# A change to a kernel

A Trainium2 kernel in raw Bass. Each change is traced through the code before it is run; then its result is given, and at the end why.

## The inputs

From the reference program:

~~~python
kernel_name = 'mk_decoder_postln_d1_seqx_r8_5c6ec9'
~~~

The reference program's inputs, by name, type and shape:

~~~text
x: float32 [16, 64, 256]
ctx_1024: float32 [16, 64, 128]
L0_attn_Wq: float32 [256, 256]
L0_attn_Wk: float32 [256, 256]
L0_attn_Wv: float32 [256, 256]
L0_attn_Wo: float32 [256, 256]
L0_attn_Wbeta: float32 [256, 16]
L0_attn_ln_w: float32 [16, 16]
L0_attn_ln_b: float32 [16, 16]
L0_attn_Wg1: float32 [256, 16]
L0_attn_Wg2: float32 [16, 256]
L0_attn_norm_w: float32 [256]
L0_xattn_Wq: float32 [256, 2048]
L0_xattn_Wk: float32 [128, 2048]
L0_xattn_Wv: float32 [128, 2048]
L0_xattn_Wo: float32 [2048, 256]
L0_xattn_gq: float32 [128]
L0_xattn_gk: float32 [128]
L0_ffn_w_gate_up: float32 [1408, 256]
L0_ffn_w_down: float32 [256, 704]
~~~

## The kernel

This version passes the check below. Parts that the changes do not touch are left out, as marked.

~~~python
from contextlib import ExitStack
import concourse.bass as bass
from concourse import mybir
F32 = mybir.dt.float32
BF16 = mybir.dt.bfloat16
ALU = mybir.AluOpType
ACT = mybir.ActivationFunctionType
AX = mybir.AxisListType
P = 128
B, T, D = 16, 64, 256
H, DH, C = 16, 16, 16
NCH = T // C
KT = D // P
XH, XD, CD = 16, 128, 128
FF = 704
NT = B * T // P
CW = KT * B * C
G = KT * B
NW1 = 2 * FF // P
NK2 = (FF + P - 1) // P
FFL = FF - (NK2 - 1) * P
FP = FF // 2
# ... lines 23 to 28 stand in the diff
    with stack:
        slab_words = 53200
        stack.enter_context(nc.sbuf_tensor("slab", [P, slab_words], F32))
        base = nc.sbuf_base - slab_words * 4
        cursor = [0]
        at_of = {}
        def place(name, words, dtype=F32, parts=P, over=None):
            n = words if dtype == F32 else words * 2
            if over:
                at_of[name] = at_of[over]
                return nc.alloc_sbuf_tensor_at(name, [parts, n], dtype, offset=base + at_of[over] * 4)
            at_of[name] = cursor[0]
            t = nc.alloc_sbuf_tensor_at(name, [parts, n], dtype, offset=base + cursor[0] * 4)
            cursor[0] += (words + 7) // 8 * 8
            assert cursor[0] <= slab_words, (name, cursor[0])
            return t
        ident = place("ident", P)
        ident_b = place("ident_b", P // 2, BF16)
        ones = place("ones", P)
        mask_h = place("mask_h", 32)
        tri = place("tri", C)
        eps_t = place("eps_t", 8)
        mhalf = place("mhalf", 16)
        gqs = place("gqs", 8)
        gks = place("gks", 8)
        ctx2 = place("ctx2", B * CD)
        mvo = place("mvo", XH * D)
# ... lines 56 to 60 left out
        ogt = place("ogt", KT * B * T)
        kt_at = cursor[0]
        kt = place("kt", XH * B * T)
        after_kt = cursor[0]
        cursor[0] = kt_at
        w1n = place("w1n", NW1 * D)
        w1q = place("w1q", NW1 * D // 2, BF16)
        w2n = place("w2n", KT * FF)
        xwv = place("xwv", XH * XD)
        xwo = place("xwo", XH * D)
# ... lines 71 to 79 stand in the diff
        kq = place("kq", NCH * G * 2 * C)
        xn = place("xn", NT * D, over="kq")
        xwk = place("xwk", XH * XD)
        ctxt = place("ctxt", B * T)
        kraw = place("kraw", XH * XD)
        kss = place("kss", XH)
        krs = place("krs", XH)
        junk = place("junk", 2 * P, BF16)
        qbR = place("qbR", NCH * CW)
        sgR = place("sgR", NCH * CW)
        negeta = place("negeta", NCH * G)
        wR, bR, w2R, nwR = (place(n, KT * 32) for n in ("wR", "bR", "w2R", "nwR"))
        chain_at = cursor[0]
        kR = place("kR", NCH * CW)
        xt = place("xt", KT * B * T, over="kraw")
        tmp1 = place("tmp1", NCH * CW, over="ogt")
# ... lines 96 to 98 left out
        wg1 = place("wg1", KT * DH)
        wg2 = place("wg2", D, parts=DH)
        g1t = place("g1t", B * T, parts=DH)
        ss = place("ss", NCH * G)
        sd = place("sd", NCH * G)
        xwvt = place("xwvt", XH * CD, over="kraw")
        diag = place("diag", NW1 * P)
        w2q = place("w2q", KT * FF // 2, BF16)
        prelim_end = cursor[0]
        cursor[0] = chain_at
        khR, xc, sq, xh, gw = (place(n, CW) for n in ("khR", "xc", "sq", "xh", "gw"))
        gx = place("gx", CW, over="sq")
        dd = place("dd", CW, over="khR")
        uR = place("uR", CW, over="sq")
# ... lines 113 to 125 stand in the diff
        qraw_ss = place("qss", XH)
        qjunk = place("qjunk", BANK)
        qtok = place("qtok", 2 * BANK)
        qt = place("qt", XH * P)
        rq = place("rq", XH)
        mx = place("mx", XH)
        sm = place("sm", XH)
        rsm = place("rsm", XH)
        pr = place("pr", 2 * XH * T)
        pt = place("pt", XH * T)
        cxp = place("cxp", XH * P)
# ... lines 137 to 156 left out
        ps = stack.enter_context(nc.psum_tensor("ps", [P, 8 * BANK], F32))
        def bank(n, w=BANK, at=0):
            return ps[:, n * BANK + at:n * BANK + at + w]
        sems = {}
        def sem(name):
            if name not in sems:
                sems[name] = stack.enter_context(nc.semaphore(name))
            return sems[name]
        def groups(ap, w):
            return ap.rearrange("p (g w) -> p g w", w=w)
        def spread(ap, n, w):
            return ap.rearrange("p (g o) -> p g o", o=1).broadcast_to([P, n, w])
        def per_feature(ap):
            return ap.rearrange("p (a o w) -> p a o w", o=1, w=32).broadcast_to([P, KT, B // 2, 32])
        def chunk4(ap):
            return ap.rearrange("p (a b w) -> p a b w", a=KT, w=32)
        def block_of(ap):
# ... lines 174 to 179 stand in the diff
            jobs.append((kind, key, by))
        for n in range(4):
            job("xt", n, by="act" if n < 2 else "dve")
        for kind, by in (("k", "dve"), ("q", "act"), ("v", "dve"), ("beta", "act")):
            for hh in range(KT):
                for half in range(2):
                    job(kind, hh, half, by=by)
# ... lines 187 to 191 left out
        for n in range(2):
            job("ctxt", n, by="act")
# ... lines 194 to 204 left out
        index_of = {(k, key): n for n, (k, key, _) in enumerate(jobs)}
# ... lines 206 to 209 left out
        for i in range(-1, NT + 2):
            if 0 <= i - 1 < NT:
                turns += [("cp", i - 1, n, "act") for n in range(4)]
            if 0 <= i - 2 < NT:
                turns += [("xqt", i - 2, 0, "act")] + [("gu", i - 2, n, "dve") for n in range(4)]
            if 0 <= i + 1 < NT:
                turns += [("wo", i + 1, 0, "dve")]
            if 0 <= i - 1 < NT:
                turns += [("y", i - 1, 0, "dve")]
            if 0 <= i - 2 < NT:
                turns += [("hqt", i - 2, 0, "act"), ("down", i - 2, 0, "dve")]
            if 0 <= i + 1 < NT:
                turns += [("x1t", i + 1, 0, "act")]
        turn_of = {t[:3]: n for n, t in enumerate(turns)}
        def turn_emptied(kind, i, n=0):
            at = turn_of[(kind, i, n)]
            by = turns[at][3]
            return sem("turn_" + by), sum(1 for t in turns[:at + 1] if t[3] == by)
        tps = []
        for i in range(NT + 1):
            if i >= 1:
                tps += [("pt", i - 1, 0), ("pt", i - 1, 1)]
# ... lines 232 to 237 stand in the diff
            def load(dst, src, name):
                sp.dma_start(dst, src).then_inc(sem("ld_" + name), 16)
            def load_x():
# ... lines 241 to 246 left out
                load(t[:, :].rearrange("p (k n) -> p k n", k=KT), w.rearrange("(k p) n -> p k n", p=P), name)
            load(wg2[:, :], Wg2, "wg")
            load(w1n[:, :].rearrange("p (k n) -> p k n", n=D), w1_in.rearrange("(k p) n -> p k n", p=P), "w1")
# ... lines 250 to 256 stand in the diff
            load(xwq[:, :].rearrange("p (k n) -> p k n", k=KT), XWq.rearrange("(k p) n -> p k n", p=P), "xwq")
            o = out.rearrange("b t d -> (b t) d")
            for i in range(NT):
                sp.wait_ge(sem("x3_ready"), i + 1)
                sp.dma_start(o[i * P:(i + 1) * P, :], x3[:, (i % 2) * D:(i % 2 + 1) * D]).then_inc(sem("stored%d" % (i % 2)), 16)
            sp.wait_ge(sem("stored0"), 16 * (NT // 2))
            sp.wait_ge(sem("stored1"), 16 * (NT // 2))
        @block.tensor
        def _(pe):
            mm = nc.tensor.matmul
            def wait(pair):
                pe.wait_ge(*pair)
            def open_job(kind, *key):
                n = index_of[(kind, key)]
# ... lines 271 to 273 left out
            def done(ins):
                ins.then_inc(sem("job_done"), 1)
            pe.wait_ge(sem("consts"), 3)
            for n in range(4):
# ... lines 278 to 281 left out
                for t in range(4):
                    i = half * 4 + t
                    last = nc.tensor.transpose(bank(bk, P, t * P), xn[:, i * D + kt_ * P:i * D + (kt_ + 1) * P], ident[:, :])
                done(last)
# ... lines 286 to 334 left out
            for n in range(3):
                bk = open_job("s1", n)
                w = min(BANK, NW1 * P - n * BANK)
                last = mm(bank(bk, w), ones[:, :], diag[:, n * BANK:n * BANK + w], start=True, stop=True)
                done(last)
# ... lines 340 to 342 left out
            done(mm(bank(bk, D), ones[:, :], diag[:, 0:D], start=True, stop=True))
            pe.wait_ge(sem("w1q_ready"), 1)
            for n in range(4):
                k, part = n // 2, n % 2
                bk = open_job("w1t", n)
                o = bank(bk).bitcast(BF16)
                lo, hi = (0, 6) if part == 0 else (6, NW1)
                for t in range(lo, hi):
                    last = nc.tensor.transpose(o[:, (t - lo) * P:(t - lo + 1) * P], w1q[:, t * D + k * P:t * D + (k + 1) * P], ident_b[:, :])
                done(last)
            pe.wait_ge(sem("w2q_ready"), 1)
            for n in range(2):
                bk = open_job("w2t", n)
                o = bank(bk).bitcast(BF16)
                for t in range(3):
                    k = n * 3 + t
                    w = P if k < NK2 - 1 else FFL
                    for r in range(KT):
# ... lines 361 to 436 stand in the diff
                    wait(turn_emptied(*turns[at - 2][:3]))
                return 6 + at % 2
            def turn_done(ins):
                ins.then_inc(sem("turn_done"), 1)
            def q_quarter(i, qn):
                n = 4 * i + qn
                if qn == 0:
# ... lines 444 to 448 left out
                for k in range(KT):
                    last = mm(bank(n % 2), x1t[:, (i % 2) * D + k * P:(i % 2) * D + (k + 1) * P],
                              xwq[:, k * XH * XD + qn * BANK:k * XH * XD + (qn + 1) * BANK], start=k == 0, stop=k == KT - 1)
# ... lines 452 to 457 left out
            def q_transpose(i, n):
                pe.wait_ge(sem("q_evac"), 4 * i + n + 1)
                bk = open_tp("qt", i, n)
                for t in range(4):
                    last = nc.tensor.transpose(bank(bk, P, t * P), qtok[:, (n % 2) * BANK + t * P:(n % 2) * BANK + (t + 1) * P], ident[:, :])
                last.then_inc(sem("tp_done"), 1)
            def p_transpose(i):
                pe.wait_ge(sem("p_ready"), i + 1)
                for n in range(2):
                    bk = open_tp("pt", i, n)
                    for t in range(4):
                        col = (i % 2) * XH * T + (n * 4 + t) * P
# ... lines 470 to 503 left out
            def gate_up(i):
                wait(turn_emptied("xqt", i))
                for n in range(4):
                    bk = open_turn("gu", i, n)
                    col = (n % 2) * FF + (n // 2) * FP
# ... lines 509 to 512 left out
            def ffn_down(i):
# ... lines 514 to 522 left out
                for k in range(NK2):
                    w = P if k < NK2 - 1 else FFL
                    last = mm(bank(bk, D), hqt[0:w, k * P:(k + 1) * P], w2t[0:w, k * D:(k + 1) * D], start=k == 0, stop=k == NK2 - 1)
                turn_done(last)
            def ttt_out(i):
                bk = open_turn("wo", i)
                for k in range(KT):
                    last = mm(bank(bk, D), ogt[:, k * B * T + i * P:k * B * T + (i + 1) * P], wo[:, k * D:(k + 1) * D],
                              start=k == 0, stop=k == KT - 1)
                turn_done(last)
            def x1_transpose(i):
                pe.wait_ge(sem("x1_ready"), i + 1)
                bk = open_turn("x1t", i)
                for k in range(KT):
                    last = nc.tensor.transpose(bank(bk, P, k * P), xn[:, i * D + k * P:i * D + (k + 1) * P], ident[:, :])
                turn_done(last)
            pe.wait_ge(sem("ttt_done"), 1)
            pe.wait_ge(sem("ld_wo"), 16)
            pe.wait_ge(sem("kt_ready"), 4 * NT)
            for i in range(-1, NT + 2):
                cur, prev, last2, nxt = 0 <= i < NT, 0 <= i - 1 < NT, 0 <= i - 2 < NT, 0 <= i + 1 < NT
                if cur:
                    q_quarter(i, 0)
                    q_quarter(i, 1)
                if prev:
# ... lines 548 to 578 left out
        def _(act):
            A = nc.scalar.activation
# ... lines 581 to 613 left out
            A(sd[:, :], ss[:, :], ACT.Sqrt, bias=eps_t[:, 0:1], scale=1.0).then_inc(sem("k_root"), 1)
# ... lines 615 to 625 left out
            for hh in range(KT):
                for half in range(2):
                    bk = job_at("gate", hh, half)
                    emptied(A(chunk_halves(tmp1, hh, half), bank(bk).rearrange("p (c w) -> p c w", c=2), ACT.Sigmoid))
            for n in range(2):
                bk = job_at("ctxt", n)
                emptied(A(ctxt[:, n * BANK:(n + 1) * BANK], bank(bk), ACT.Copy))
            for n in range(4):
                bk = job_at("xwvt", n)
                emptied(A(xwvt[:, n * BANK:(n + 1) * BANK], bank(bk), ACT.Copy))
            for n in range(8):
                bk = job_at("mvo", n)
                emptied(A(mvo[:, n * BANK:(n + 1) * BANK], bank(bk), ACT.Copy))
            for n in range(3):
                bk = job_at("s1", n)
                w = min(BANK, NW1 * P - n * BANK)
                emptied(A(s1[:, n * BANK:n * BANK + w], bank(bk, w), ACT.Copy))
            bk = job_at("s2", 0)
            emptied(A(s2[:, :], bank(bk, D), ACT.Copy))
            for n in range(4):
                bk = job_at("w1t", n)
                k, part = n // 2, n % 2
                lo, hi = (0, 6) if part == 0 else (6, NW1)
                emptied(A(w1t[:, (k * NW1 + lo) * P:(k * NW1 + hi) * P], bank(bk).bitcast(BF16)[:, 0:(hi - lo) * P], ACT.Copy))
            bk = job_at("w2t", 0)
            emptied(A(w2t[:, 0:3 * D], bank(bk).bitcast(BF16)[:, 0:3 * D], ACT.Copy))
            bk = job_at("w2t", 1)
# ... lines 653 to 703 stand in the diff
                return 6 + at % 2
            def freed(ins):
                ins.then_inc(sem("turn_act"), 1)
            def q_quarter(i, qn):
                n = 4 * i + qn
# ... lines 709 to 711 left out
                if n >= 2:
                    j, m = (i, qn - 2) if qn >= 2 else (i - 1, qn + 2)
                    act.wait_ge(sem("tp_done"), tp_of[("qt", j, m)] + 1)
                if qn == 0 and i >= 1:
                    act.wait_ge(sem("rq_ready"), i)
                for t in range(4):
                    h = qn * 4 + t
                    A(qjunk[:, t * P:(t + 1) * P], bank(n % 2, P, t * P), ACT.Square, accum_out=qraw_ss[:, h:h + 1])
                A(qtok[:, (n % 2) * BANK:(n % 2 + 1) * BANK], bank(n % 2), ACT.Copy).then_inc(sem("q_evac"), 1)
            def tp_out(kind, i, n):
                at = tp_of[(kind, i, n)]
                act.wait_ge(sem("tp_done"), at + 1)
                if kind == "qt":
                    if n == 0 and i >= 1:
                        act.wait_ge(sem("sc_done"), i)
                    ins = A(qt[:, n * BANK:(n + 1) * BANK], bank(2 + at % 2), ACT.Copy, scale=gqs[:, 0:1])
                else:
                    ins = A(pt[:, n * BANK:(n + 1) * BANK], bank(2 + at % 2), ACT.Copy)
# ... lines 730 to 737 left out
            def exp_p(i):
                act.wait_ge(sem("z_ready"), i + 1)
                z = pr[:, (i % 2) * XH * T:(i % 2 + 1) * XH * T]
                A(z, z, ACT.Exp, scale=XD ** -0.5).then_inc(sem("e_ready"), 1)
# ... lines 742 to 788 left out
        def _(dve):
            V = nc.vector
            steps = [0]
            def step(ins):
                steps[0] += 1
                ins.then_inc(sem("dve_step"), 1)
                dve.wait_ge(sem("dve_step"), steps[0])
# ... lines 796 to 802 left out
            V.tensor_copy(wbrep[:, :].rearrange("p (g e) -> p g e", e=DH), spread(wbeta[:, :], KT * H, DH)).then_inc(sem("wbrep_ready"), 1)
# ... lines 804 to 811 left out
            V.tensor_reduce(mask_h[:, :], kb[:, 0:P].rearrange("p (j w) -> p w j", w=32), AX.X, ALU.add).then_inc(sem("masks"), 1)
            V.tensor_reduce(tri[:, :], kb[:, P:2 * P].rearrange("p (j w) -> p w j", w=C), AX.X, ALU.add).then_inc(sem("masks"), 1)
# ... lines 814 to 820 left out
            V.tensor_reduce(ss[:, :], groups(tmp1[:, :], DH), AX.X, ALU.add).then_inc(sem("k_sumsq"), 1)
# ... lines 822 to 828 left out
            V.tensor_tensor(groups(kR[:, :], DH), groups(kR[:, :], DH), spread(ss[:, :], NCH * G, DH), ALU.mult)\
# ... lines 830 to 837 left out
            step(V.tensor_scalar(negeta[:, :].rearrange("p (g o) -> p g o", o=1), groups(sgR[:, :], DH)[:, :, 0:1], -2.0, None, ALU.mult))
            dve.wait_ge(sem("prep_act"), emptied_by(index_of[("gate", (1, 1))])[1])
            V.transpose(sgR[:, :], tmp1[:, :]).then_inc(sem("g_rows"), 1)
            for name, src, n, w, q in (("w1", w1n, NW1, D, w1q), ("w2", w2n, KT, FF, w2q)):
                dve.wait_ge(sem("ld_" + name), 16)
                step(V.tensor_reduce(ss[:, 0:n], groups(src[:, 0:n * w], w), AX.X, ALU.max, apply_absolute_value=True))
                if name == "w2":
                    dve.wait_ge(sem("diag_ready"), 1)
                step(V.tensor_scalar(sd[:, 0:n], ss[:, 0:n], 1.0 / 127.0, Q_EPS, ALU.mult, ALU.max))
# ... lines 847 to 864 stand in the diff
                if c == 0:
                    dve.wait_ge(sem("p_rows"), 1)
                    step(V.tensor_reduce(m1[:, :], groups(pR[:, own], DH), AX.X, ALU.add))
                    step(V.tensor_scalar(rn[:, :], ne, TTT_EPS ** -0.5, None, ALU.mult))
                    step(V.scalar_tensor_tensor(out=groups(dd[:, :], DH), in0=spread(m1[:, :], G, DH), scalar=-1.0 / DH,
# ... lines 870 to 882 stand in the diff
                    step(V.tensor_tensor(groups(xh[:, :], DH), groups(xc[:, :], DH), spread(rs[:, :], G, DH), ALU.mult))
                    step(V.tensor_tensor(chunk4(gw[:, :]), chunk4(xh[:, :]), per_feature(w2R[:, :]), ALU.mult))
                    step(V.tensor_tensor(gw[:, :], gw[:, :], pR[:, own], ALU.add))
                    step(V.tensor_tensor(gx[:, :], gw[:, :], xh[:, :], ALU.mult))
                    V.tensor_reduce(m1[:, :], groups(gw[:, :], DH), AX.X, ALU.add)
                    step(V.tensor_reduce(m2[:, :], groups(gx[:, :], DH), AX.X, ALU.add))
                    V.tensor_tensor(rn[:, :], rs[:, :], ne, ALU.mult)
                    step(V.scalar_tensor_tensor(out=groups(dd[:, :], DH), in0=spread(m1[:, :], G, DH), scalar=-1.0 / DH,
                                                in1=groups(gw[:, :], DH), op0=ALU.mult, op1=ALU.add))
                    step(V.tensor_tensor(groups(gx[:, :], DH), groups(xh[:, :], DH), spread(m2[:, :], G, DH), ALU.mult))
# ... lines 893 to 927 stand in the diff
                dve.wait_ge(sem("og_final"), c + 1)
                o = ogt[:, :].rearrange("p (a b c s) -> p c a b s", a=KT, b=B, c=NCH)[:, c]
                ins = V.transpose(o, oR[:, :])
                ins.then_inc(sem("o_feat"), 1)
            kb_rows(0)
            a_masked(0)
            for c in range(NCH):
# ... lines 935 to 948 stand in the diff
            V.tensor_copy(junk[:, 0:1], ors[:, 0:1]).then_inc(sem("ttt_done"), 1)
            def turn(kind, i, n=0):
                at = turn_of[(kind, i, n)]
                dve.wait_ge(sem("turn_done"), at + 1)
                return 6 + at % 2
            def freed(ins, kind, i, n=0):
                ins.then_inc(sem("turn_dve"), 1)
                dve.wait_ge(*turn_emptied(kind, i, n))
# ... lines 957 to 963 left out
            def quantise(dst, src, scale_to):
                step(V.tensor_reduce(am[:, 0:1], src, AX.X, ALU.max, apply_absolute_value=True))
                step(V.tensor_scalar(scale_to, am[:, 0:1], 1.0 / 127.0, Q_EPS, ALU.mult, ALU.max))
                step(V.reciprocal(inv[:, 0:1], scale_to))
                step(V.tensor_scalar(dst[0], src, inv[:, 0:1], ROUND, ALU.mult, ALU.add))
                return V.tensor_scalar(dst[1], dst[0], ROUND, None, ALU.subtract)
            dve.wait_ge(sem("ld_x"), 64)
            for i in range(-1, NT + 2):
                cur, prev, last2, nxt = 0 <= i < NT, 0 <= i - 1 < NT, 0 <= i - 2 < NT, 0 <= i + 1 < NT
                if cur:
                    z = pr[:, (i % 2) * XH * T:(i % 2 + 1) * XH * T]
                    s = ps[:, 4 * BANK:6 * BANK]
# ... lines 976 to 979 left out
                    V.tensor_tensor(groups(z, T), groups(s, T), spread(mx[:, :], XH, T), ALU.subtract).then_inc(sem("s_read"), 1)
# ... lines 981 to 1024 left out
        def _(pool):
            GP = nc.gpsimd
            steps = [0]
            def step(ins):
                steps[0] += 1
                ins.then_inc(sem("pool_step"), 1)
                pool.wait_ge(sem("pool_step"), steps[0])
# ... lines 1032 to 1050 left out
            GP.memset(junk[:, 0:1], 0.0).then_inc(sem("mask_parts"), 1)
            pool.wait_ge(sem("ld_vec"), 16 * 12)
            GP.tensor_tensor(w2R[:, :], wR[:, :], wR[:, :], ALU.mult).then_inc(sem("consts"), 1)
            def k_blocks(c):
                if c >= 1:
                    pool.wait_ge(sem("a_done"), c)
                    pool.wait_ge(sem("kbr_ready"), c)
# ... lines 1058 to 1062 left out
            for c in range(NCH):
                own = slice(c * CW, (c + 1) * CW)
                if c == 0:
                    pool.wait_ge(sem("prep_dve"), sum(1 for j in jobs if j[2] == "dve"))
                step(GP.tensor_tensor(pR[:, own], kR[:, own], pR[:, own], ALU.subtract))
                step(GP.tensor_tensor(chunk4(pR[:, own]), chunk4(pR[:, own]), per_feature(bR[:, :]), ALU.add))
                ins = GP.tensor_tensor(chunk4(pR[:, own]), chunk4(pR[:, own]), per_feature(wR[:, :]), ALU.mult)
                if c == NCH - 1:
# ... lines 1071 to 1074 left out
            GP.tensor_tensor(groups(w1n[:, :], D), groups(w1n[:, :], D), spread(ss[:, 64:64 + NW1], NW1, D), ALU.mult)\
                .then_inc(sem("w1_scaled"), 1)
            idb = ident[:, :].rearrange("p (o w) -> p o w", o=1)
            GP.tensor_tensor(groups(diag[:, :], P), idb.broadcast_to([P, NW1, P]), spread(sd[:, 0:NW1], NW1, P), ALU.mult)\
                .then_inc(sem("diag_ready"), 1)
            pool.wait_ge(sem("w2_scale"), 1)
            GP.tensor_tensor(groups(w2n[:, :], FF), groups(w2n[:, :], FF), spread(ss[:, 64:64 + KT], KT, FF), ALU.mult)\
                .then_inc(sem("w2_scaled"), 1)
            pool.wait_ge(sem("job_done"), index_of[("s1", (2,))] + 1)
            GP.tensor_tensor(groups(diag[:, 0:D], P), idb.broadcast_to([P, KT, P]), spread(sd[:, 0:KT], KT, P), ALU.mult)\
                .then_inc(sem("diag_ready"), 1)
            pool.wait_ge(sem("q_rows"), 1)
# ... lines 1087 to 1097 stand in the diff
                pool.wait_ge(sem("ors_ready"), 2 * c + 1)
                if c == 0:
                    pool.wait_ge(sem("g_rows"), 1)
                step(GP.tensor_tensor(groups(oR[:, :], DH), groups(oxc[:, :], DH), spread(ors[:, :], G, DH), ALU.mult))
                step(GP.tensor_tensor(chunk4(oR[:, :]), chunk4(oR[:, :]), per_feature(wR[:, :]), ALU.mult))
                step(GP.tensor_tensor(oR[:, :], oR[:, :], qbR[:, own], ALU.add))
                GP.tensor_tensor(oR[:, :], oR[:, :], sgR[:, own], ALU.mult).then_inc(sem("og_ready"), 1)
            def out_scaled(c):
                pool.wait_ge(sem("ors_ready"), 2 * c + 2)
# ... lines 1107 to 1118 stand in the diff
            out_scaled(NCH - 1)
            norms = [0]
            def inverse_root():
                norms[0] += 1
                pool.wait_ge(sem("var_ready"), norms[0])
                step(GP.tensor_scalar(rstd[:, 1:2], mv[:, 1:2], LN_EPS, None, ALU.add))
                GP.tensor_tensor(rstd[:, 0:1], rstd[:, 1:2], mhalf[:, 0:1], ALU.pow).then_inc(sem("rstd_ready"), 1)
            pool.wait_ge(sem("ttt_done"), 1)
            for i in range(-1, NT + 2):
                cur, prev, last2, nxt = 0 <= i < NT, 0 <= i - 1 < NT, 0 <= i - 2 < NT, 0 <= i + 1 < NT
                if cur:
                    z = pr[:, (i % 2) * XH * T:(i % 2 + 1) * XH * T]
                    pool.wait_ge(sem("q_evac"), 4 * i + 4)
                    step(GP.tensor_scalar(rq[:, :], qraw_ss[:, :], 1.0 / XD, RMS_EPS, ALU.mult, ALU.add))
                    GP.tensor_tensor(rq[:, :], rq[:, :], mhalf[:, :], ALU.pow).then_inc(sem("rq_ready"), 1)
                    pool.wait_ge(sem("rq_ready"), i + 1)
                    pool.wait_ge(sem("s_read"), i + 1)
                    GP.tensor_tensor(groups(z, T), groups(z, T), spread(rq[:, :], XH, T), ALU.mult).then_inc(sem("z_ready"), 1)
                    pool.wait_ge(sem("rsm_ready"), i + 1)
                    GP.tensor_tensor(groups(z, T), groups(z, T), spread(rsm[:, :], XH, T), ALU.mult).then_inc(sem("p_ready"), 1)
# ... lines 1139 to 1145 left out
def kernel(**inputs):
# ... lines 1147 to 1152 left out
    for name in _INS:
        a = _np.ascontiguousarray(inputs[name])
        arrays[f"in_{name}_dram"] = a
        args.append(nc.dram_tensor(f"in_{name}_dram", a.shape, _mybir.dt.from_np(a.dtype), kind="ExternalInput").ap())
    for i, (shape, dtype) in enumerate(_OUTS):
        dt = _mybir.dt.from_np(_np.dtype(dtype))
        args.append(nc.dram_tensor(f"out_{i}_dram", shape, dt, kind="ExternalOutput").ap())
# ... lines 1160 to 1163 left out
~~~

## The check

Each version is built for the chip and then run in the instruction-level simulator with its race detector on. The run must end, and the outputs must be finite and agree with the reference within bounds. A version can fail by a data race, a semaphore race, a deadlock, NaN or inf, wrong values, a read of memory that it has not written, or a refusal by the build. The simulator fills memory that was never written with NaN and refuses most reads of bytes that still belong to an earlier tile.

## Change 1, to the kernel above

~~~diff
--- before.py
+++ after.py
@@ -23,6 +23,9 @@
 ROUND = 12582912.0
 TTT_EPS, RMS_EPS, LN_EPS, Q_EPS = 1e-6, 1e-5, 1e-5, 1e-8
 BANK = 512
+GW = 2 * C + 32
+KEY_BANKS, KEY_LAG = 3, 3
+NKU = 4 * NT
 def decoder_block(nc, x, ctx_in, Wq, Wk, Wv, Wo, Wbeta, ln_w, ln_b, Wg1, Wg2, norm_w,
                   XWq, XWk, XWv, XWo, gq, gk, w1_in, w2_in, out):
     stack = ExitStack()
@@ -71,9 +74,7 @@
         assert cursor[0] <= kt_at + 6 * XH * P
         cursor[0] = kt_at + 6 * XH * P
         pR = place("pR", NCH * CW)
-        at2 = place("at2", 2 * CW)
-        oxc = place("oxc", CW)
-        osq = place("osq", CW)
+        ak = place("ak", G * (C + 32))
         assert cursor[0] <= after_kt
         cursor[0] = after_kt
         ttt_at = cursor[0]
@@ -113,13 +114,13 @@
         uT = place("uT", CW, over="xc")
         ubt = place("ubt", 2 * CW, over="xh")
         ub = place("ub", 2 * CW)
-        st2 = place("st2", 2 * 2 * CW)
+        st = place("st", 2 * CW)
+        sup = place("sup", CW)
         m1, m2, vs, sdc, rs, rn = (place(n, G) for n in ("m1", "m2", "vs", "sdc", "rs", "rn"))
-        oR = place("oR", CW)
+        qhR, oxc, osq, oR = (place(n, CW) for n in ("qhR", "oxc", "osq", "oR"))
         om, ovs, osd, ors = (place(n, G) for n in ("om", "ovs", "osd", "ors"))
         cursor[0] = max(cursor[0], prelim_end)
         kb = place("kb", 2 * CW)
-        kbr = place("kbr", 2 * CW)
         cursor[0] = ttt_at + NT * D
         xwq = place("xwq", KT * XH * XD)
         x1t = place("x1t", 2 * KT * P)
@@ -174,6 +175,7 @@
             n = ap.shape[1]
             return ap.rearrange("p g (o s) -> p g o s", o=1).broadcast_to([P, n, 2, C])
         mask4 = mask_h[:, :].rearrange("p (o h s) -> p o h s", o=1, h=2).broadcast_to([P, G, 2, C])
+        mask_half = mask_h[:, :].rearrange("p (o h s) -> p o h s", o=1, h=2).broadcast_to([P, B, 2, C])
         kq_g = kq[:, :].rearrange("p (g t s) -> p t g s", t=2, s=C)
         jobs = []
         def job(kind, *key, by):
@@ -232,6 +234,13 @@
             if i < NT:
                 tps += [("qt", i, n) for n in range(4)]
         tp_of = {t: n for n, t in enumerate(tps)}
+        key_turns = []
+        for n in range(NKU + KEY_LAG):
+            if n < NKU:
+                key_turns.append(("project", n))
+            if n >= KEY_LAG:
+                key_turns.append(("transpose", n - KEY_LAG))
+        key_of = {t: n for n, t in enumerate(key_turns)}
         block = stack.enter_context(nc.Block())
         @block.sync
         def _(sp):
@@ -250,7 +259,7 @@
             load(w2n[:, :].rearrange("p (k n) -> p k n", n=FF), w2_in.rearrange("(k p) n -> p k n", p=P), "w2")
             load(xwo[:, :].rearrange("p (h n) -> p h n", n=D), XWo.rearrange("(h p) n -> p h n", p=XD), "xwo")
             load(wo[:, :].rearrange("p (k n) -> p k n", k=KT), Wo.rearrange("(k p) n -> p k n", p=P), "wo")
-            sp.wait_ge(sem("qh_done"), NCH)
+            sp.wait_ge(sem("mg_done"), 2 * NCH)
             load_x()
             sp.wait_ge(sem("ttt_done"), 1)
             sp.wait_ge(sem("kt_ready"), NT * 4)
@@ -361,76 +370,75 @@
                         last = nc.tensor.transpose(o[0:w, (t * KT + r) * P:(t * KT + r + 1) * P],
                                                    w2q[:, r * FF + k * P:r * FF + k * P + w], ident_b[:, :])
                 done(last)
-            def k_project(i):
-                for qn in range(4):
-                    n = 4 * i + qn
-                    if n >= 1:
-                        pe.wait_ge(sem("k_evac"), n)
-                    mm(bank(6), ctxt[:, i * P:(i + 1) * P], xwk[:, qn * BANK:(qn + 1) * BANK], start=True, stop=True)\
-                        .then_inc(sem("k_done"), 1)
-            def k_transpose(i):
-                pe.wait_ge(sem("k_scaled"), i + 1)
-                for n in range(4):
-                    m = 4 * i + n
-                    if m >= 1:
-                        pe.wait_ge(sem("kt_ready"), m)
+            def key_bank(kind, n):
+                at = key_of[(kind, n)]
+                if at >= KEY_BANKS:
+                    pe.wait_ge(sem("key_emptied"), at - KEY_BANKS + 1)
+                return 5 + at % KEY_BANKS
+            def key_unit(n):
+                if n < NKU:
+                    i, qn = n // 4, n % 4
+                    bk = key_bank("project", n)
+                    mm(bank(bk), ctxt[:, i * P:(i + 1) * P], xwk[:, qn * BANK:(qn + 1) * BANK], start=True, stop=True)\
+                        .then_inc(sem("key_done"), 1)
+                m = n - KEY_LAG
+                if m >= 0:
+                    bk = key_bank("transpose", m)
+                    pe.wait_ge(sem("k_scaled"), m + 1)
                     for t in range(4):
-                        h = n * 4 + t
-                        last = nc.tensor.transpose(bank(7, P, t * P), kraw[:, h * XD:(h + 1) * XD], ident[:, :])
-                    last.then_inc(sem("kt_done"), 1)
-            def tiles():
-                for g in range(G):
+                        h = m % 4 * 4 + t
+                        last = nc.tensor.transpose(bank(bk, P, t * P), kraw[:, h * XD:(h + 1) * XD], ident[:, :])
+                    last.then_inc(sem("key_done"), 1)
+            def tiles(h):
+                for g in range(h * B, (h + 1) * B):
                     for j in range(4):
                         yield g, j, slice(32 * j, 32 * j + 32)
             def scores_ttt(c):
                 pe.wait_ge(sem("kb_ready"), c + 1)
-                for g, j, part in tiles():
-                    col = ((c * G + g) * 2 + 1) * C
-                    last = mm(ps[part, 4 * BANK + g * C:4 * BANK + (g + 1) * C], kb[part, g * 32:(g + 1) * 32],
-                              kq[part, col:col + C], start=True, stop=True)
+                if c >= 1:
+                    pe.wait_ge(sem("at_ready"), c)
+                for h in range(KT):
+                    for g, j, part in tiles(h):
+                        col = ((c * G + g) * 2 + 1) * C
+                        last = mm(ps[part, 4 * BANK + g * C:4 * BANK + (g + 1) * C], kb[part, g * 32:(g + 1) * 32],
+                                  kq[part, col:col + C], start=True, stop=True)
                 last.then_inc(sem("a_done"), 1)
-            def state_products(c):
-                pe.wait_ge(sem("s_ready"), c)
-                if c >= 2:
-                    pe.wait_ge(sem("qh_read"), c - 1)
-                for g, j, part in tiles():
-                    at = (c % 2) * 2 * BANK + g * 32
+            def state_products(c, h):
+                pe.wait_ge(sem("s_ready"), 2 * (c - 1) + h + 1)
+                for g, j, part in tiles(h):
                     col = (c * G + g) * 2 * C
-                    last = mm(ps[part, at:at + 32], st2[part, (c % 2) * 2 * CW + g * 32:(c % 2) * 2 * CW + (g + 1) * 32],
-                              kq[part, col:col + 32], start=g % B == 0, stop=False, skip_group_check=True)
+                    last = mm(ps[part, g * GW:g * GW + 2 * C], st[part, g * 32:(g + 1) * 32],
+                              kq[part, col:col + 2 * C], start=g % (BANK // GW) == 0, stop=False, skip_group_check=True)
                 last.then_inc(sem("kh_done"), 1)
-            def own_terms(c):
+            def own_terms(c, h):
                 pe.wait_ge(sem("at_ready"), c + 1)
-                for g, j, part in tiles():
-                    at = (c % 2) * 2 * BANK + g * 32 + C
-                    last = mm(ps[part, at:at + C], ub[part, g * 32:(g + 1) * 32],
-                              at2[part, (c % 2) * CW + g * C:(c % 2) * CW + (g + 1) * C],
-                              start=c == 0 and g % B == 0, stop=True, skip_group_check=True)
-                last.then_inc(sem("qh_done"), 1)
-            def state_update(c):
                 pe.wait_ge(sem("kbr_ready"), c + 1)
-                pe.wait_ge(sem("at_ready"), c + 1)
-                for g, j, part in tiles():
-                    at = 4 * BANK + g * 32
-                    last = mm(ps[part, at:at + 32], kbr[part, g * 32:(g + 1) * 32], ub[part, g * 32:(g + 1) * 32],
-                              start=True, stop=True)
-                last.then_inc(sem("st_done"), 1)
+                pe.wait_ge(sem("ub_ready"), 2 * c + h + 1)
+                w = C + 32 if c < NCH - 1 else C
+                for g, j, part in tiles(h):
+                    last = mm(ps[part, g * GW + C:g * GW + C + w], ub[part, g * 32:(g + 1) * 32],
+                              ak[part, g * (C + 32):g * (C + 32) + w],
+                              start=c == 0 and g % (BANK // GW) == 0, stop=True, skip_group_check=True)
+                last.then_inc(sem("mg_done"), 1)
             for by in ("act", "dve"):
                 pe.wait_ge(sem("prep_" + by), sum(1 for j in jobs if j[2] == by))
             scores_ttt(0)
             for c in range(NCH):
-                if c > 0:
-                    k_transpose(2 * c - 1)
-                k_project(2 * c)
-                pe.wait_ge(sem("ub_ready"), c + 1)
+                for k in range(2):
+                    key_unit(8 * c + k)
                 if c < NCH - 1:
-                    state_update(c)
-                    state_products(c + 1)
                     scores_ttt(c + 1)
-                own_terms(c)
-                k_transpose(2 * c)
-                k_project(2 * c + 1)
-            k_transpose(NT - 1)
+                for k in range(2, 5):
+                    key_unit(8 * c + k)
+                own_terms(c, 0)
+                own_terms(c, 1)
+                for k in range(5, 8):
+                    key_unit(8 * c + k)
+                if c < NCH - 1:
+                    state_products(c + 1, 0)
+                    state_products(c + 1, 1)
+            for k in range(KEY_LAG):
+                key_unit(NKU + k)
             def open_turn(kind, i, n=0):
                 at = turn_of[(kind, i, n)]
                 if at >= 2:
@@ -653,51 +661,45 @@
             A(w2t[:, 3 * D:5 * D], bank(bk).bitcast(BF16)[:, 0:2 * D], ACT.Copy)
             emptied(A(w2t[0:FFL, 5 * D:6 * D], bank(bk)[0:FFL, :].bitcast(BF16)[:, 2 * D:3 * D], ACT.Copy))
             act.wait_ge(sem("ld_gain"), 32)
-            def k_quarter(i, qn):
-                act.wait_ge(sem("k_done"), 4 * i + qn + 1)
-                if 4 * i + qn >= 1:
-                    act.wait_ge(sem("k_evac"), 4 * i + qn)
-                if qn == 0 and i >= 1:
-                    act.wait_ge(sem("kt_done"), 4 * i)
-                for t in range(4):
-                    h = qn * 4 + t
-                    A(junk[:, t * P:(t + 1) * P], bank(6, P, t * P), ACT.Square, accum_out=kss[:, h:h + 1])
-                A(kraw[:, qn * BANK:(qn + 1) * BANK], bank(6), ACT.Copy).then_inc(sem("k_evac"), 1)
-            def k_out(i):
-                for n in range(4):
-                    act.wait_ge(sem("kt_done"), 4 * i + n + 1)
-                    A(kt[:, (4 * i + n) * BANK:(4 * i + n + 1) * BANK], bank(7), ACT.Copy, scale=gks[:, 0:1])\
-                        .then_inc(sem("kt_ready"), 1)
-            def o_square(c):
-                act.wait_ge(sem("oxc_ready"), c + 1)
-                A(osq[:, :], oxc[:, :], ACT.Square).then_inc(sem("osq_ready"), 1)
-                act.wait_ge(sem("ovs_ready"), 2 * c + 1)
-                A(osd[:, :], ovs[:, :], ACT.Sqrt, bias=eps_t[:, 0:1], scale=1.0 / DH).then_inc(sem("osd_ready"), 1)
-            def o_square2(c):
-                act.wait_ge(sem("og_ready"), c + 1)
-                A(osq[:, :], oR[:, :], ACT.Square).then_inc(sem("osq_ready"), 1)
-                act.wait_ge(sem("ovs_ready"), 2 * c + 2)
-                A(osd[:, :], ovs[:, :], ACT.Sqrt, bias=eps_t[:, 0:1], scale=1.0 / DH).then_inc(sem("osd_ready"), 1)
+            def key_wait(kind, n):
+                at = key_of[(kind, n)]
+                act.wait_ge(sem("key_done"), at + 1)
+                return 5 + at % KEY_BANKS
+            def key_unit(n):
+                if n < NKU:
+                    bk = key_wait("project", n)
+                    if n >= 1:
+                        act.wait_ge(sem("key_emptied"), key_of[("project", n - 1)] + 1)
+                    if n >= 4:
+                        act.wait_ge(sem("key_done"), key_of[("transpose", n - 4)] + 1)
+                    for t in range(4):
+                        h = n % 4 * 4 + t
+                        A(junk[:, t * P:(t + 1) * P], bank(bk, P, t * P), ACT.Square, accum_out=kss[:, h:h + 1])
+                    A(kraw[:, n % 4 * BANK:(n % 4 + 1) * BANK], bank(bk), ACT.Copy).then_inc(sem("key_emptied"), 1)
+                m = n - KEY_LAG
+                if m >= 0:
+                    bk = key_wait("transpose", m)
+                    A(kt[:, m * BANK:(m + 1) * BANK], bank(bk), ACT.Copy, scale=gks[:, 0:1]).then_inc(sem("key_emptied"), 1)
+            def root_of(vs, out, ready, n, done):
+                act.wait_ge(sem(ready), n)
+                A(out[:, :], vs[:, :], ACT.Sqrt, bias=eps_t[:, 0:1], scale=1.0 / DH).then_inc(sem(done), 1)
             for c in range(NCH):
+                key_unit(8 * c)
                 if c > 0:
-                    act.wait_ge(sem("xc_ready"), c)
-                    A(sq[:, :], xc[:, :], ACT.Square).then_inc(sem("sq_ready"), 1)
-                    act.wait_ge(sem("vs_ready"), c)
-                    A(sdc[:, :], vs[:, :], ACT.Sqrt, bias=eps_t[:, 0:1], scale=1.0 / DH).then_inc(sem("sd_ready"), 1)
+                    root_of(vs, sdc, "vs_ready", c, "sd_ready")
+                for k in range(1, 5):
+                    key_unit(8 * c + k)
                 if c > 0:
-                    k_out(2 * c - 1)
-                for qn in range(4):
-                    k_quarter(2 * c, qn)
+                    root_of(ovs, osd, "ovs_ready", 2 * c - 1, "osd_ready")
+                for k in range(5, 7):
+                    key_unit(8 * c + k)
                 if c > 0:
-                    o_square(c - 1)
-                k_out(2 * c)
-                for qn in range(4):
-                    k_quarter(2 * c + 1, qn)
-                if c > 0:
-                    o_square2(c - 1)
-            o_square(NCH - 1)
-            o_square2(NCH - 1)
-            k_out(NT - 1)
+                    root_of(ovs, osd, "ovs_ready", 2 * c, "osd_ready")
+                key_unit(8 * c + 7)
+            for k in range(KEY_LAG):
+                key_unit(NKU + k)
+            for n in (1, 2):
+                root_of(ovs, osd, "ovs_ready", 2 * (NCH - 1) + n, "osd_ready")
             def turn(kind, i, n=0):
                 at = turn_of[(kind, i, n)]
                 act.wait_ge(sem("turn_done"), at + 1)
@@ -847,18 +849,20 @@
                 V.reciprocal(ss[:, 64:64 + n], sd[:, 0:n]).then_inc(sem(name + "_scale"), 1)
                 dve.wait_ge(sem(name + "_scaled"), 1)
                 V.tensor_scalar(q[:, 0:n * w], src[:, 0:n * w], ROUND, ROUND, ALU.add, ALU.subtract).then_inc(sem(name + "q_ready"), 1)
+            ak_g = groups(ak[:, :], C + 32)
             def kb_rows(c):
                 dve.wait_ge(sem("kb_ready"), c + 1)
                 if c >= 1:
-                    dve.wait_ge(sem("st_done"), c)
-                V.transpose(kbr[:, :], kb[:, :]).then_inc(sem("kbr_ready"), 1)
+                    dve.wait_ge(sem("mg_done"), 2 * c)
+                V.transpose(ak_g[:, :, C:C + 32], groups(kb[:, :], 32)).then_inc(sem("kbr_ready"), 1)
             def a_masked(c):
                 dve.wait_ge(sem("a_done"), c + 1)
-                if c >= 2:
-                    dve.wait_ge(sem("qh_done"), c - 1)
                 m = tri[:, :].rearrange("p (o s) -> p o s", o=1).broadcast_to([P, G, C])
-                V.tensor_tensor(groups(at2[:, (c % 2) * CW:(c % 2 + 1) * CW], C), groups(bank(4), C), m, ALU.mult)\
-                    .then_inc(sem("at_ready"), 1)
+                V.tensor_tensor(ak_g[:, :, 0:C], groups(bank(4), C), m, ALU.mult).then_inc(sem("at_ready"), 1)
+            def half_bank(h, lo, hi):
+                return ps[:, h * B * GW:(h + 1) * B * GW].rearrange("p (g w) -> p g w", w=GW)[:, :, lo:hi]
+            def half_of(t, h, w):
+                return groups(t[:, h * B * w:(h + 1) * B * w], w)
             def chain(c):
                 own = slice(c * CW, (c + 1) * CW)
                 ne = negeta[:, c * G:(c + 1) * G]
@@ -870,13 +874,13 @@
                                                 in1=groups(pR[:, own], DH), op0=ALU.mult, op1=ALU.add))
                     step(V.tensor_tensor(groups(uR[:, :], DH), groups(dd[:, :], DH), spread(rn[:, :], G, DH), ALU.mult))
                 else:
-                    kh = ps[:, (c % 2) * 2 * BANK:(c % 2 + 1) * 2 * BANK].rearrange("p (g t s) -> p t g s", t=2, s=C)[:, 0]
-                    dve.wait_ge(sem("kh_done"), c)
-                    step(V.transpose(khR[:, :], kh))
+                    for h in range(KT):
+                        dve.wait_ge(sem("kh_done"), 2 * (c - 1) + h + 1)
+                        step(V.transpose(half_of(khR, h, C), half_bank(h, 0, C)))
                     step(V.tensor_reduce(m1[:, :], groups(khR[:, :], DH), AX.X, ALU.add))
-                    V.scalar_tensor_tensor(out=groups(xc[:, :], DH), in0=spread(m1[:, :], G, DH), scalar=-1.0 / DH,
-                                           in1=groups(khR[:, :], DH), op0=ALU.mult, op1=ALU.add).then_inc(sem("xc_ready"), 1)
-                    dve.wait_ge(sem("sq_ready"), c)
+                    step(V.scalar_tensor_tensor(out=groups(xc[:, :], DH), in0=spread(m1[:, :], G, DH), scalar=-1.0 / DH,
+                                                in1=groups(khR[:, :], DH), op0=ALU.mult, op1=ALU.add))
+                    step(V.tensor_tensor(sq[:, :], xc[:, :], xc[:, :], ALU.mult))
                     V.tensor_reduce(vs[:, :], groups(sq[:, :], DH), AX.X, ALU.add).then_inc(sem("vs_ready"), 1)
                     dve.wait_ge(sem("sd_ready"), c)
                     step(V.reciprocal(rs[:, :], sdc[:, :]))
@@ -893,35 +897,39 @@
                     step(V.scalar_tensor_tensor(out=dd[:, :], in0=gx[:, :], scalar=-1.0 / DH, in1=dd[:, :], op0=ALU.mult, op1=ALU.add))
                     step(V.tensor_tensor(groups(uR[:, :], DH), groups(dd[:, :], DH), spread(rn[:, :], G, DH), ALU.mult))
                 step(V.transpose(uT[:, :], uR[:, :]))
-                step(V.tensor_tensor(ubt[:, :].rearrange("p (g h s) -> p g h s", h=2, s=C), block_of(groups(uT[:, :], C)), mask4, ALU.mult))
-                if c >= 1:
-                    dve.wait_ge(sem("qh_done"), c)
-                V.transpose(ub[:, :], ubt[:, :]).then_inc(sem("ub_ready"), 1)
-            def state(c):
-                dve.wait_ge(sem("st_done"), c + 1)
-                new = st2[:, ((c + 1) % 2) * 2 * CW:((c + 1) % 2 + 1) * 2 * CW]
-                upd = ps[:, 4 * BANK:6 * BANK]
-                if c == 0:
-                    V.tensor_copy(new, upd).then_inc(sem("s_ready"), 1)
-                else:
-                    V.tensor_tensor(new, st2[:, (c % 2) * 2 * CW:(c % 2 + 1) * 2 * CW], upd, ALU.add).then_inc(sem("s_ready"), 1)
+                for h in range(KT):
+                    step(V.tensor_tensor(ubt[:, h * CW:(h + 1) * CW].rearrange("p (g h s) -> p g h s", h=2, s=C),
+                                         block_of(half_of(uT, h, C)), mask_half, ALU.mult))
+                    if c >= 1:
+                        dve.wait_ge(sem("mg_done"), 2 * c)
+                    V.transpose(ub[:, h * CW:(h + 1) * CW], ubt[:, h * CW:(h + 1) * CW]).then_inc(sem("ub_ready"), 1)
+            def after_own_terms(c, h):
+                dve.wait_ge(sem("mg_done"), 2 * c + h + 1)
+                V.transpose(half_of(qhR, h, C), half_bank(h, C, 2 * C)).then_inc(sem("qh_read"), 1)
+                if c < NCH - 1:
+                    own = slice(h * CW, (h + 1) * CW)
+                    dve.wait_ge(sem("qh_read"), 2 * c + h + 1)
+                    if c == 0:
+                        V.transpose(groups(st[:, own], 32), half_bank(h, 2 * C, GW)).then_inc(sem("s_ready"), 1)
+                    else:
+                        step(V.transpose(groups(sup[:, :], 32), half_bank(h, 2 * C, GW)))
+                        V.tensor_tensor(st[:, own], st[:, own], sup[:, :], ALU.add).then_inc(sem("s_ready"), 1)
+                        dve.wait_ge(sem("s_ready"), 2 * c + h + 1)
+            def mean_square(x):
+                step(V.tensor_tensor(osq[:, :], x, x, ALU.mult))
+                V.tensor_reduce(ovs[:, :], groups(osq[:, :], DH), AX.X, ALU.add).then_inc(sem("ovs_ready"), 1)
             def out_a(c):
-                qh = ps[:, (c % 2) * 2 * BANK:(c % 2 + 1) * 2 * BANK].rearrange("p (g t s) -> p t g s", t=2, s=C)[:, 1]
-                dve.wait_ge(sem("qh_done"), c + 1)
-                if c >= 1:
-                    dve.wait_ge(sem("o_feat"), c)
-                V.transpose(oR[:, :], qh).then_inc(sem("qh_read"), 1)
-                dve.wait_ge(sem("qh_read"), c + 1)
-                step(V.tensor_reduce(om[:, :], groups(oR[:, :], DH), AX.X, ALU.add))
-                V.scalar_tensor_tensor(out=groups(oxc[:, :], DH), in0=spread(om[:, :], G, DH), scalar=-1.0 / DH,
-                                       in1=groups(oR[:, :], DH), op0=ALU.mult, op1=ALU.add).then_inc(sem("oxc_ready"), 1)
-                dve.wait_ge(sem("osq_ready"), 2 * c + 1)
-                V.tensor_reduce(ovs[:, :], groups(osq[:, :], DH), AX.X, ALU.add).then_inc(sem("ovs_ready"), 1)
+                dve.wait_ge(sem("qh_read"), 2 * c + 2)
+                step(V.tensor_reduce(om[:, :], groups(qhR[:, :], DH), AX.X, ALU.add))
+                step(V.scalar_tensor_tensor(out=groups(oxc[:, :], DH), in0=spread(om[:, :], G, DH), scalar=-1.0 / DH,
+                                            in1=groups(qhR[:, :], DH), op0=ALU.mult, op1=ALU.add))
+                mean_square(oxc[:, :])
+            def out_a2(c):
                 dve.wait_ge(sem("osd_ready"), 2 * c + 1)
                 V.reciprocal(ors[:, :], osd[:, :]).then_inc(sem("ors_ready"), 1)
             def out_b(c):
-                dve.wait_ge(sem("osq_ready"), 2 * c + 2)
-                V.tensor_reduce(ovs[:, :], groups(osq[:, :], DH), AX.X, ALU.add).then_inc(sem("ovs_ready"), 1)
+                dve.wait_ge(sem("og_ready"), c + 1)
+                mean_square(oR[:, :])
                 dve.wait_ge(sem("osd_ready"), 2 * c + 2)
                 V.reciprocal(ors[:, :], osd[:, :]).then_inc(sem("ors_ready"), 1)
             def out_c(c):
@@ -935,14 +943,18 @@
                 chain(c)
                 if c >= 1:
                     out_a(c - 1)
+                after_own_terms(c, 0)
+                if c >= 1:
+                    out_a2(c - 1)
+                after_own_terms(c, 1)
                 if c < NCH - 1:
-                    state(c)
                     kb_rows(c + 1)
                     a_masked(c + 1)
                 if c >= 1:
                     out_b(c - 1)
                     out_c(c - 1)
             out_a(NCH - 1)
+            out_a2(NCH - 1)
             out_b(NCH - 1)
             out_c(NCH - 1)
             dve.wait_ge(sem("o_feat"), NCH)
@@ -1087,11 +1099,13 @@
             for c in range(NCH):
                 own = slice(c * CW, (c + 1) * CW)
                 step(GP.tensor_tensor(chunk4(qbR[:, own]), chunk4(qbR[:, own]), per_feature(bR[:, :]), ALU.add))
-            def k_scale(i):
-                pool.wait_ge(sem("k_evac"), 4 * i + 4)
-                step(GP.tensor_scalar(krs[:, :], kss[:, :], 1.0 / XD, RMS_EPS, ALU.mult, ALU.add))
-                step(GP.tensor_tensor(krs[:, :], krs[:, :], mhalf[:, :], ALU.pow))
-                GP.tensor_tensor(groups(kraw[:, :], XD), groups(kraw[:, :], XD), spread(krs[:, :], XH, XD), ALU.mult)\
+            def k_scale(n):
+                own = slice(n % 4 * BANK, (n % 4 + 1) * BANK)
+                head = slice(n % 4 * 4, (n % 4 + 1) * 4)
+                pool.wait_ge(sem("key_emptied"), key_of[("project", n)] + 1)
+                step(GP.tensor_scalar(krs[:, head], kss[:, head], 1.0 / XD, RMS_EPS, ALU.mult, ALU.add))
+                step(GP.tensor_tensor(krs[:, head], krs[:, head], mhalf[:, 0:4], ALU.pow))
+                GP.tensor_tensor(groups(kraw[:, own], XD), groups(kraw[:, own], XD), spread(krs[:, head], 4, XD), ALU.mult)\
                     .then_inc(sem("k_scaled"), 1)
             def out_gated(c):
                 own = slice(c * CW, (c + 1) * CW)
@@ -1107,12 +1121,14 @@
                 step(GP.tensor_tensor(groups(oR[:, :], DH), groups(oR[:, :], DH), spread(ors[:, :], G, DH), ALU.mult))
                 GP.tensor_tensor(chunk4(oR[:, :]), chunk4(oR[:, :]), per_feature(nwR[:, :]), ALU.mult).then_inc(sem("og_final"), 1)
             for c in range(NCH):
-                k_scale(2 * c)
                 if c < NCH - 1:
                     k_blocks(c + 1)
+                for k in range(5):
+                    k_scale(8 * c + k)
                 if c >= 1:
                     out_gated(c - 1)
-                k_scale(2 * c + 1)
+                for k in range(5, 8):
+                    k_scale(8 * c + k)
                 if c >= 1:
                     out_scaled(c - 1)
             out_gated(NCH - 1)
~~~

### Trace

1. Hunks in order.
   - Constants: GW = 64, KEY_BANKS = KEY_LAG = 3, NKU = 32.
   - SBUF: `ak` (1536 words) replaces `at2`, `oxc` and `osq` at the tail of the kt region. `st` and `sup` replace `st2`. `qhR`, `oxc` and `osq` join `oR`. `kbr` goes.
   - `mask_half` and the `key_turns`/`key_of` table are added.
   - Sync: the wait before `load_x` becomes `mg_done` ≥ 8.
   - PE: key work becomes `key_unit` on banks 5–7 (`key_done`, `key_emptied`, `k_scaled`). Scores use bank 4. State products and own terms share banks 0–3 (`kh_done`, `mg_done`).
   - ACT: `key_unit` and `root_of` replace `k_quarter`, `k_out`, `o_square` and `o_square2`.
   - DVE: `kb_rows`, `a_masked`, `chain`, `after_own_terms`, `mean_square`, `out_a`, `out_a2`, `out_b`.
   - Pool: `k_scale` works per quarter, in a new order.

2. Space. The kt region swaps 2048 words for 1536. The chain region changes by -2048 + 1536 + 1536 = +1024, and `kbr` returns 1024 after the `max`. The top of this layout does not grow, so the space question closes.

3. PSUM layout. G = 32 groups of 64 words are 2048 words, which is banks 0–3, eight groups to a bank. A half is 16 groups, or two banks: half 0 is banks 0–1, half 1 is banks 2–3. Scores take 32·16 = 512 words, all of bank 4. Keys take 5 + at % 3. There is no overlap.

4. Do the accumulation flags hold? `state_products` sets `start=g % (BANK // GW) == 0` for every j, so each bank × quadrant is cleared once, by the first group in it. Groups 1–7 find clear bits and overwrite. `own_terms` for c ≥ 1 has start False and writes columns 16..64 of each group: 16..32 have bits set and add, 32..64 have bits clear and overwrite. The Trainium skill's PSUM page states exactly this first-matmul-only idiom for groups on disjoint columns. For c = 0, `own_terms` does the clearing. For c = 3, w = 16 and only the query columns are written. The flags are right.

5. Is the state correct? `own_terms` computes ub.T @ kbr, while the old update was kbr.T @ ub. The new product is its transpose, and `V.transpose(groups(st[:, own], 32), half_bank(h, 2 * C, GW))` transposes each 32×32 block back. The c ≥ 1 path does so through `sup` and adds. `ak` columns 0..16 hold masked scores and 16..48 hold transposed `kb`, both written by DVE before `at_ready` and `kbr_ready`. Values agree.

6. Are banks 0–3 shared safely? `own_terms(c, h)` waits `ub_ready` ≥ 2c+h+1, which follows both stepped reads into `khR`. `state_products(c+1, h)` waits `s_ready` ≥ 2c+h+1. That increment follows the wait on `qh_read` and the stepped state read of the same half. PE on half 0 while DVE reads half 1 touches different banks. Closed.

7. Scores, `ak`, `kb` and `ub` reuse. `scores_ttt(c)` waits `at_ready` ≥ c, so bank 4 has been read. `kb_rows(c)` waits `mg_done` ≥ 2c before rewriting `ak`, and `a_masked(c)` follows it. `ub` is rewritten after `mg_done` ≥ 2c. Pool's `k_blocks(c)` still waits `a_done` and `kbr_ready`. Closed.

8. Key pipeline counts. Turns 0, 1, 2 are projects 0–2. For n ≥ 3, project n is turn 2n−3, and transpose m is turn 2m+4. Project 3 is turn 3, bank 5, and waits `key_emptied` ≥ 1. Transpose 0 is turn 4, bank 6, and waits ≥ 2. Middle: project 16 is turn 29 and transpose 13 is turn 30. Last: transpose 31 is turn 66 by the formula.

9. Correction to step 8's last item: after project 31 (turn 59) and transpose 28 (turn 60) no projects remain, so transposes 29, 30, 31 are turns 61, 62, 63. The code uses `key_of`, not the formula, so both engines see 64 turns. ACT empties in the same order. ACT waits for transpose n−4 before refilling its `kraw` quarter, and that transpose follows `k_scaled`, hence Pool's reads of `kss`. Closed.

10. Does the chunk loop stall across engines? In chunk c PE reaches `own_terms` after transposes up to 8c+1, and Pool has run k_scale up to 8c+4 before it needs `ors_ready` in `out_gated(c-1)`. ACT's `root_of` for `vs` comes after one key unit, which PE issues without needing the chain. DVE's `out_a(c-1)` waits `qh_read` ≥ 2c, from the previous chunk. `after_own_terms(c, 0)` precedes `out_a2`, and PE does not wait on `out_a2`. No cycle is seen here.

11. Removed output waits. `out_a` no longer waits `o_feat`, but DVE no longer writes `oR` there. Pool's next `oR` write waits `ors_ready`, which DVE raises several instructions after the `out_c` transpose on the same in-order queue. `oxc` is rewritten only after `og_final`. No clear fault.

12. Now each semaphore whose producer was removed.
    - `k_done`, `k_evac`, `kt_done`, `st_done`, `qh_done`, `xc_ready`, `sq_ready`, `oxc_ready`, `osq_ready`: the printed waits go with them.
    - `kt_ready`: its producer was `k_out`, `.then_inc(sem("kt_ready"), 1)`, four for each of NT = 8, giving 32. The new copy is `A(kt[:, m * BANK:(m + 1) * BANK], bank(bk), ACT.Copy, scale=gks[:, 0:1]).then_inc(sem("key_emptied"), 1)`, which raises `key_emptied` only.

13. Are there still waits on `kt_ready`? Sync keeps `sp.wait_ge(sem("kt_ready"), NT * 4)` as a context line in the diff, before loading `xwq`. PE keeps `pe.wait_ge(sem("kt_ready"), 4 * NT)` before the cross-attention loop, in a place no hunk touches. Both need 32.

14. Could an unprinted line raise it? Unprinted lines are unchanged. The old `k_out` supplied exactly 32, and `k_transpose` used `kt_ready` ≥ m to guard bank 7 turn by turn, which a second producer would have spoilt. No printed line of the new version increments it. The name is created lazily by `sem`, so it builds as an ordinary semaphore at 0.

15. Consequence. The recurrence finishes and `ttt_done` rises. PE then stops at `kt_ready` ≥ 32 with value 0. Sync stops at the same wait, so `xwq` never loads. `q_evac` and `turn_done` never come, and ACT, DVE and Pool block behind PE. No output is stored.

16. Weighing. Layout, accumulation, state transposition and key turns hold in the printed lines. The orphaned `kt_ready` waits fail on every schedule. A race report earlier in the run is possible, mainly around the dropped `o_feat` wait, but weak. The forecast is a hang at the start of the second phase.

Verdict before the run: it deadlocks (chance of passing: 3 in 100).

### Result

The version deadlocked.

~~~text
DeadlockException: Deadlock detected!
simulate(): machine quiescent with 35 timeline(s) still parked — deadlock:
  core 0 I-186: parked on SemWait { wait: SyncWait { sync_type: semaphore, id: 112, ant_name: Some("kt_ready"), wait_mode: sem_ge_imm, wait_value: Some(32), wait_reg: None }, receive_overhead_ns: 0 }
  core 0 I-2116: parked on SemWait { wait: SyncWait { sync_type: semaphore, id: 112, ant_name: Some("kt_ready"), wait_mode: sem_ge_imm, wait_value: Some(32), wait_reg: None }, receive_overhead_ns: 29 }
  core 0 I-3751: parked on SemWait { wait: SyncWait { sync_type: semaphore, id: 137, ant_name: Some("turn_done"), wait_mode: sem_ge_imm, wait_value: Some(2), wait_reg: None }, receive_overhead_ns: 8 }
[cut]
~~~

## Trying a fix

Steps 12 to 15 found this fault: I-186 and I-2116 are parked on `kt_ready` at 32, which nothing raises, and I-3751 on `turn_done` at 2 follows. Both printed waits need the count of `key_emptied`, which ACT raises 64 times. The message is cut.

~~~diff
--- before.py
+++ after.py
@@ -263,5 +263,5 @@
             load_x()
             sp.wait_ge(sem("ttt_done"), 1)
-            sp.wait_ge(sem("kt_ready"), NT * 4)
+            sp.wait_ge(sem("key_emptied"), len(key_turns))
             load(xwq[:, :].rearrange("p (k n) -> p k n", k=KT), XWq.rearrange("(k p) n -> p k n", p=P), "xwq")
             o = out.rearrange("b t d -> (b t) d")
@@ -547,5 +547,5 @@
             pe.wait_ge(sem("ttt_done"), 1)
             pe.wait_ge(sem("ld_wo"), 16)
-            pe.wait_ge(sem("kt_ready"), 4 * NT)
+            pe.wait_ge(sem("key_emptied"), len(key_turns))
             for i in range(-1, NT + 2):
                 cur, prev, last2, nxt = 0 <= i < NT, 0 <= i - 1 < NT, 0 <= i - 2 < NT, 0 <= i + 1 < NT
~~~

ACT raises `key_emptied` once per turn, 32 projects and 32 transposes, so 64 is reached only after the last copy into `kt`, and banks 5 to 7 are then read as well. That lets the `xwq` load and the second phase start safely. The risk is a third wait on `kt_ready` in a left-out line, or a race that the hang hid, in the reuse of `oR`. Neither shows in the printed lines. Chance of passing: 87 in 100.

The patched version passed the check.

The pass confirms that the two waits were the fault and that no wait on `kt_ready` in a left-out line holds the run; the patched version was not run on a chip. The patch cures it. At 64 each wait asks for what 32 on `kt_ready` asked for, the last copy into `kt`, so nothing of the change is given up.

## Why change 1 failed

The rule comes from the code: a wait needs an increment, and each wait must ask for no more than its semaphore is raised. Before the change, the ACT copies in `k_out` raised `kt_ready` exactly as often as both waits asked. On a chip the failing version would be expected to hang too: the Trainium skill's page on hangs names unsatisfiable semaphore waits as a cause. Not run there.

The trace in hindsight. The forecast was right. Steps 12 to 15 decided it.

Step 8's "transpose 31 is turn 66" is false: it is turn 63, as step 9 corrects. Step 6's "follows ... the stepped state read" is false for c = 0, where the transpose of `half_bank` itself raises `s_ready`; its conclusion stands.

Step 10's "PE does not wait on `out_a2`" holds only for a direct wait. For c ≥ 1, `state_products(c + 1, 1)` waits for an `s_ready` increment that DVE raises after `out_a2(c - 1)`. No cycle follows from it: the ACT root that `out_a2(c - 1)` awaits comes after key units that PE issues before `own_terms(c, 0)`.

Step 14 reasoned about left-out lines; the waits parked at 32 support it. The doubt in step 16 about the dropped `o_feat` wait is settled for the simulator only: the patched version drops it too and passes.

To carry over. When a rewrite replaces the block that raises a semaphore, search the whole kernel, including lines the diff leaves alone and other engines, for waits on that name, and match each against the increments that remain.
